# A change to a kernel

A Trainium2 kernel in raw Bass. Each change is traced through the code before it is run; then its result is given, and at the end why.

## The inputs

From the reference program:

~~~python
kernel_name = 'mk_dlrm_tower_d1_rec_r8_b840f8'
~~~

The reference program's inputs, by name, type and shape:

~~~text
dense_ctx: float32 [512, 16]
ids: int32 [512, 27]
tbl_0: float32 [12500, 128]
tbl_1: float32 [125000, 128]
tbl_2: float32 [1250, 128]
tbl_3: float32 [12500, 128]
tbl_4: float32 [12500, 128]
tbl_5: float32 [12500, 128]
tbl_6: float32 [1250, 128]
tbl_7: float32 [1000, 128]
tbl_8: float32 [1000, 128]
tbl_9: float32 [12500, 128]
tbl_10: float32 [1250, 128]
tbl_11: float32 [1250, 128]
tbl_12: float32 [12500, 128]
tbl_13: float32 [1250, 128]
tbl_14: float32 [1000, 128]
tbl_15: float32 [12500, 128]
tbl_16: float32 [1250, 128]
tbl_17: float32 [12500, 128]
tbl_18: float32 [1000, 128]
tbl_19: float32 [1250, 128]
tbl_20: float32 [1250, 128]
tbl_21: float32 [1000, 128]
tbl_22: float32 [1000, 128]
tbl_23: float32 [1250, 128]
tbl_24: float32 [1000, 128]
tbl_25: float32 [1000, 128]
tbl_26: float32 [1000, 128]
W_top1: float32 [3823, 512]
b_top1: float32 [512]
W_top2: float32 [512, 256]
b_top2: float32 [256]
W_top3: float32 [256, 1]
~~~

## The kernel

This version passes the check below. Lines that stand in the diff are not repeated here, as marked.

~~~python
import concourse.bass as bass
from concourse import mybir
from contextlib import ExitStack
P = 128
B, F, D = 512, 27, 128
# ... lines 6 to 38 stand in the diff
HALF = QUAD // 2
# ... lines 40 to 60 stand in the diff
    ctx = ExitStack()
    with ctx:
        def sb(name, shape, dt=fp32):
            return ctx.enter_context(nc.sbuf_tensor(name, shape, dt))
        def bank(name):
            return ctx.enter_context(nc.psum_tensor(name, [P, 512], fp32))
        def sem(name):
            return ctx.enter_context(nc.semaphore(name))
# ... lines 69 to 92 stand in the diff
        ids_float = w_lo[0:GF, HOT0 - 1, :]
# ... lines 94 to 108 stand in the diff
        lookup_copied = sem("lookup_copied")
        const_loaded = sem("const_loaded")
# ... lines 111 to 117 stand in the diff
        hi_ready = sem("hi_ready")
        split_ready = sem("split_ready")
        feature_summed = sem("feature_summed")
        w_loaded = [sem(f"w_loaded{i}") for i in range(W_SLOTS)]
        w_hi_ready = sem("w_hi_ready")
# ... lines 123 to 143 stand in the diff
            return range(*TURNS[n]) if n < len(TURNS) else range(0)
        def split_home(i, of):
            kind, k = SPLITS[i]
            return of[:, W0 + k, :] if kind == "t" else of[:, k, :]
        def raw_home(i):
            return w_raw[:, i % W_SLOTS, :]
        def ones(q):
            b = q % HOT_SLOTS
            return (w_hi, w_lo)[b // 6][:, HOT0 + b % 6, :]
# ... lines 153 to 173 stand in the diff
            def load_w(n):
                if n >= W_SLOTS:
                    sp.wait_ge(w_lo_ready, n - W_SLOTS + 1)
                dst = raw_home(n)
                kind, k = SPLITS[n]
                if kind == "t":
                    half = VC // 2 * D
                    src = tables[GX * GF + k // 2].rearrange("(p c) d -> p (c d)", p=P)[:, k % 2 * half:(k % 2 + 1) * half]
                elif k < F:
                    src = w1_emb[k * D:(k + 1) * D, :]
                elif k < NW:
                    src = w1_rest[(k - F) * P:(k - F + 1) * P, :]
                else:
                    dst = dst.rearrange("p (c n) -> p c n", c=2)
                    src = w2[(k - NW) * 2 * P:(k - NW + 1) * 2 * P, :].rearrange("(c k) n -> k c n", c=2)
# ... lines 189 to 213 stand in the diff
            nc.gpsimd.memset(ident[:], 0.0).then_inc(ident_zeroed, 1)
            pool.wait_ge(ident_zeroed, 1)
            nc.gpsimd.affine_select(out=ident[:], in_=ident[:], compare_op=ALU.not_equal, fill=1.0, base=0,
                                    pattern=[[-1, P]], channel_multiplier=1).then_inc(ident_ready, 1)
            nc.gpsimd.iota(table_row[:], pattern=[[1, VC]], base=0, channel_multiplier=VC,
                           allow_small_or_imprecise_dtypes=True).then_inc(rows_numbered, 1)
            pool.wait_ge(ids_loaded, 16)
            for i, n in enumerate(GATHERS):
                t, g = SEQ[n]
                if i >= ROW_SLOTS:
                    pool.wait_ge(transposed, i - ROW_SLOTS + 1)
                for c in range(GF):
                    f = g * GF + c
                    nc.gpsimd.indirect_dma_start(
                        out=rows[:, i % ROW_SLOTS, c, :], out_offset=None, in_=tables[f][:, :],
                        in_offset=bass.IndirectOffsetOnAxis(ap=idx[:, t, f:f + 1], axis=0),
                    ).then_inc(gathered[i % ROW_SLOTS], 16)
        @block.scalar
# ... lines 232 to 285 stand in the diff
                split_hi(n)
                for w in w_turn(n):
                    if w >= HI_AT_START:
# ... lines 289 to 321 stand in the diff
                                        ALU.subtract).then_inc(w_lo_ready, 1)
# ... lines 323 to 372 stand in the diff
            dve.wait_ge(look_ids_loaded, 16)
            nc.vector.tensor_copy(ids_float, ids_int).then_inc(look_ids_ready, 1)
            dve.wait_ge(rows_numbered, 1)
            for half in range(LO_AT_START):
                for q in range(half * VC // 2, (half + 1) * VC // 2):
                    build_ones(q)
                split_w_lo(half)
            for n in range(N):
                split(n)
                for w in w_turn(n):
                    if w >= LO_AT_START:
# ... lines 384 to 403 stand in the diff
                i = GATHERS.index(n)
                pe.wait_ge(gathered[i % ROW_SLOTS], 16 * GF * (i // ROW_SLOTS + 1))
                if i >= TR_BANKS:
                    pe.wait_ge(split_ready, GATHERS[i - TR_BANKS] + 1)
                for c in range(GF):
                    last = nc.tensor.transpose(tr_ps[i % TR_BANKS][:, c * P:(c + 1) * P], rows[:, i % ROW_SLOTS, c, :], ident[:])
                last.then_inc(transposed, 1)
            def look_up(q, low):
                c, k = divmod(q, VC)
                half, v = 2 * c + k // (VC // 2), slice(k % (VC // 2) * D, (k % (VC // 2) + 1) * D)
                if not low:
                    pe.wait_ge(ones_built, q + 1)
                pe.wait_ge(w_lo_ready if low else w_hi_ready, DONE["t", half])
                if c == 2 and k == 0:
                    pe.wait_ge(lookup_copied, 1)
                mm = nc.tensor.matmul(look_ps[c][:], (w_lo if low else w_hi)[:, W0 + half, v], ones(q),
                                      start=k == 0 and not low, stop=k == VC - 1 and low)
                if low:
# ... lines 422 to 504 stand in the diff
                if n in GATHERS:
                    transpose_group(n)
                for q in range(built(n - 2), built(n - 1)) if n else ():
                    for low in (False, True):
                        look_up(q, low)
# ... lines 510 to 539 stand in the diff
    from concourse.bass_utils import run_bass_kernel_spmd as run
    nc = bacc.Bacc("TRN2", target_bir_lowering=False, num_devices=1, dynamic_dma_scratch_size=SCRATCH)
    arrays = {}
    def dram(name, a):
        arrays[name] = a = np.ascontiguousarray(a)
        return nc.dram_tensor(name, a.shape, mybir.dt.from_np(a.dtype), kind="ExternalInput").ap()
    w1 = np.asarray(inputs["W_top1"])
    emb_rows, pairs = F * D, F * (F - 1) // 2
# ... lines 548 to 557 stand in the diff
        dram("ids_t_dram", np.asarray(inputs["ids"]).T),
        [dram(f"tbl_{f}_dram", inputs[f"tbl_{f}"]) for f in range(GX * GF)]
        + [dram(f"tbl_{f}_dram", np.concatenate([inputs[f"tbl_{f}"], np.zeros((V - len(inputs[f"tbl_{f}"]), D), w1.dtype)]))
           for f in range(GX * GF, F)],
# ... lines 562 to 574 stand in the diff
~~~

## The check

Each version is built for the chip and then run in the instruction-level simulator with its race detector on. The run must end, and the outputs must be finite and agree with the reference within bounds. A version can fail by a data race, a semaphore race, a deadlock, NaN or inf, wrong values, a read of memory that it has not written, or a refusal by the build. The simulator fills memory that was never written with NaN and refuses most reads of bytes that still belong to an earlier tile.

## Change 1, to the kernel above

~~~diff
--- before.py
+++ after.py
@@ -6,33 +6,37 @@
 NDENSE = 16
 H1, H2 = 512, 256
 T = B // P
+U = T // 2
+PB = 2 * P
 GF = 3
 G = F // GF
 ROW_SLOTS = 6
-TR_BANKS = 3
-W_SLOTS = 5
-SPLIT_SLOTS = 6
-SM_SLOTS = 2
+TR_BANKS = 2
+W_SLOTS = 8
+SPLIT_SLOTS = 3
 SCRATCH = 4096
-N = T * G
 GX = G - 1
 VC = 8
 V = VC * P
 CHUNKS = GF * VC
 HOT_SLOTS = 12
-SEQ = ((0, 0), (1, 0), (0, 1), (1, 1), (0, 2), (0, 3), (1, 2), (0, 4), (0, 5), (0, 6), (1, 3), (0, 7), (0, GX),
-       (1, 4), (1, 5), (1, GX), (1, 6), (1, 7))
-SEQ += tuple((t, g) for t in (2, 3) for g in (0, GX, 1, 2, 3, 4, 5, 6, 7))
+ORDER = ((0, 1, 2, 3, 4, 5, GX, 6, 7), (0, 1, 2, 3, 4, 5, 6, GX, 7))
+GROUPS = tuple((u, g) for u in range(U) for g in ORDER[u])
+SEQ = tuple((t, g) for u, g in GROUPS for t in ((None,) if g == GX else (2 * u, 2 * u + 1)))
+N = len(SEQ)
+GROUP_OF = tuple(i for i, (u, g) in enumerate(GROUPS) for _ in range(1 if g == GX else 2))
+END = tuple(max(n for n in range(N) if GROUP_OF[n] == i) for i in range(len(GROUPS)))
 FIRST = tuple(min(n for n in range(N) if SEQ[n][0] == t) for t in range(T))
 LAST = tuple(max(n for n in range(N) if SEQ[n][0] == t) for t in range(T))
 GATHERS = tuple(n for n in range(N) if SEQ[n][1] != GX)
-HELD = 11
+HELD = 6
 FIRST_HALF = 1
-BETWEEN = 3
-BLOCKS = ((0, 11), (11, 18), (18, 23), (23, 27))
-NZ = len(BLOCKS)
-AUX = 1 + NDENSE
-ROW0 = (0, 0, 0, AUX)
+KD = (F - 1) // 2
+NZ = 3
+FR = F // NZ
+PAIRS = FR * KD
+SPARE = P - PAIRS
+DENSE = ((2, PAIRS + 1, 0, SPARE - 1), (1, PAIRS, SPARE - 1, NDENSE - SPARE + 1))
 NW = F + NZ
 NA = NW + 2
 QUAD = 32
@@ -40,21 +44,24 @@
 ETI = P * F + QUAD - F
 W0 = NA - 2 * GF
 HOT0 = W0 - HOT_SLOTS // 2
-SPLITS, TURNS = (), ()
-for n_ in range(NA // 2):
-    more = (("t", 0), ("t", 1), ("w", 0), ("w", 1), ("w", 2), ("t", 2)) if n_ == 0 else (("w", 1 + 2 * n_), ("w", 2 + 2 * n_))
-    more += (("t", 2 + n_ // 2),) if n_ in (2, 4, 6) else ()
+W_ORDER = tuple(g * GF + c for g in ORDER[0] for c in range(GF)) + tuple(range(F, NA))
+HOT_FIRST = min(W_ORDER.index(k) for k in range(HOT0 - 1, NA))
+SPLITS = (("t", 0), ("t", 1), ("w", 0), ("w", 1), ("w", 2), ("t", 2))
+HI_AT_START, LO_AT_START = 5, 2
+TURNS = ((0, len(SPLITS)),)
+for n_ in range(1, (NA - 1) // 2 + 2):
+    more = tuple(("w", k) for k in W_ORDER[1 + 2 * n_:3 + 2 * n_])
+    more += (("t", 3 + n_ // 2),) if n_ in (1, 3, 5) else ()
     TURNS += ((len(SPLITS), len(SPLITS) + len(more)),)
     SPLITS += more
-HI_AT_START, LO_AT_START = 5, 2
 assert sorted(SPLITS) == [("t", i) for i in range(2 * GF)] + [("w", i) for i in range(NA)]
 DONE = {x: i + 1 for i, x in enumerate(SPLITS)}
-assert all(e * (e - a) + r <= P for (a, e), r in zip(BLOCKS, ROW0))
+ALL_SPLIT = len(TURNS) - 1
 def features_summed(n):
-    return min(GF * max(n, min(n + 1, 2)), GF * N - HELD)
+    return min(sum(min(GF, max(0, n - e) + (n > e)) for e in END), GF * len(GROUPS) - HELD)
 def built(n):
     return min(VC + 2 * (n + 1), CHUNKS)
-def build(nc, ids, ids_t, tables, w1_emb, w1_rest, w2, b2, w3, dense_t, scratch, out):
+def build(nc, ids, ids_t, tables, w1_emb, w1_rest, w2, b2_w3, dense_t, scratch, out):
     fp32, fp32r, u32, i32 = mybir.dt.float32, mybir.dt.float32r, mybir.dt.uint32, mybir.dt.int32
     ACT = mybir.ActivationFunctionType
     ALU = mybir.AluOpType
@@ -69,24 +76,23 @@
         idx = sb("idx", [P, T, F], u32)
         ident = sb("ident", [P, P])
         rows = sb("rows", [P, ROW_SLOTS, GF, D])
-        emb_hi = sb("emb_hi", [P, SPLIT_SLOTS, GF, P], fp32r)
-        emb_lo = sb("emb_lo", [P, SPLIT_SLOTS, GF, P], fp32r)
-        emb_sm = sb("emb_sm", [P, SM_SLOTS, ETI])
+        emb_hi = sb("emb_hi", [P, SPLIT_SLOTS, GF, 2, P], fp32r)
+        emb_lo = sb("emb_lo", [P, SPLIT_SLOTS, GF, 2, P], fp32r)
+        emb_sm = sb("emb_sm", [P, 2, ETI])
         w_hi = sb("w_hi", [P, NA, H1], fp32r)
         w_lo = sb("w_lo", [P, NA, H1], fp32r)
         w_raw = sb("w_raw", [P, W_SLOTS, H1])
-        dots = sb("dots", [P, F, QUAD])
-        h1 = w_raw[:, 0, :]
-        z = sb("z", [P, NZ, P])
-        z_hi = sb("z_hi", [P, NZ, P], fp32r)
-        z_lo = sb("z_lo", [P, NZ, P], fp32r)
-        b2_sb = sb("b2_sb", [P, H2])
-        w3_sb = sb("w3_sb", [P, H2])
-        h1t_hi = sb("h1t_hi", [P, H1 // P, P], fp32r)
-        h1t_lo = sb("h1t_lo", [P, H1 // P, P], fp32r)
-        h2 = sb("h2", [P, H2])
-        y = sb("y", [P, T])
-        y_t = w_raw[0:T, 1, 0:P]
+        late = w_raw[:].rearrange("p s n -> p (s n)")
+        h2 = late[:, 0:2 * PB].rearrange("p (m b) -> p m b", m=2)
+        z = late[:, 2 * PB:2 * PB + NZ * PB].rearrange("p (r t b) -> p r t b", r=NZ, t=2)
+        dots = late[:, 4 * H1:4 * H1 + F * QUAD].rearrange("p (g i) -> p g i", g=F)
+        y = late[0:1, 6 * H1:6 * H1 + B]
+        z_hi = sb("z_hi", [P, NZ, 2, P], fp32r)
+        z_lo = sb("z_lo", [P, NZ, 2, P], fp32r)
+        ends = sb("ends", [P, 4])
+        b2_sb, w3_sb = ends[:, 0:2], ends[:, 2:4]
+        h1t_hi = sb("h1t_hi", [P, 2, 2 * PB], fp32r)
+        h1t_lo = sb("h1t_lo", [P, 2, 2 * PB], fp32r)
         looked_up = sb("looked_up", [P, GF, B])
         ids_int = looked_up[0:GF, 0, :].bitcast(i32)
         one_row = w_hi[0:GF, HOT0 - 1, 0:GF * P]
@@ -94,15 +100,15 @@
         table_row = sb("table_row", [P, VC])
         tr_ps = [bank(f"tr_ps{i}") for i in range(TR_BANKS)]
         dot_ps = [bank(f"dot_ps{i}") for i in range(2)]
-        h1_ps = [bank(f"h1_ps{i}") for i in range(2)]
-        h2_ps = bank("h2_ps")
+        h1_ps = [[bank(f"h1_ps{u}{i}") for i in range(2)] for u in range(U)]
+        h2_ps = dot_ps
+        y_ps = dot_ps[0]
         look_ps = (dot_ps[0], dot_ps[1], dot_ps[0])
-        id_ps = (h2_ps, h1_ps[0], h1_ps[1])
+        id_ps = (h1_ps[1][0], h1_ps[1][1], h1_ps[1][0])
         ids_loaded = sem("ids_loaded")
         look_ids_loaded = sem("look_ids_loaded")
         look_ids_ready = sem("look_ids_ready")
         ids_spread = sem("ids_spread")
-        ids_copied = sem("ids_copied")
         rows_numbered = sem("rows_numbered")
         ones_built = sem("ones_built")
         ones_used = sem("ones_used")
@@ -111,7 +117,7 @@
         ident_zeroed = sem("ident_zeroed")
         ident_ready = sem("ident_ready")
         pads_ready = sem("pads_ready")
-        z_zeroed = sem("z_zeroed")
+        z_set = sem("z_set")
         gathered = [sem(f"gathered{i}") for i in range(ROW_SLOTS)]
         transposed = sem("transposed")
         emb_sm_ready = sem("emb_sm_ready")
@@ -123,21 +129,18 @@
         w_lo_ready = sem("w_lo_ready")
         dots_done = sem("dots_done")
         dots_copied = sem("dots_copied")
-        dots_stored = [sem(f"dots_stored{r}") for r in range(NZ)]
-        dense_loaded = sem("dense_loaded")
-        z_loaded = [sem(f"z_loaded{h}") for h in range(2)]
+        dots_stored = [sem(f"dots_stored{q}") for q in range(2)]
+        dense_loaded = [sem(f"dense_loaded{i}") for i in range(2)]
+        z_loaded = [sem(f"z_loaded{r}") for r in range(NZ)]
         z_hi_ready = sem("z_hi_ready")
         z_ready = sem("z_ready")
         h1_done = sem("h1_done")
-        h1_ready = sem("h1_ready")
-        h1t_done = sem("h1t_done")
         h1t_hi_ready = sem("h1t_hi_ready")
         h1t_ready = sem("h1t_ready")
         h2_done = sem("h2_done")
-        h2_out = sem("h2_out")
+        h2_ready = [sem(f"h2_ready{m}") for m in range(2)]
+        y_done = sem("y_done")
         y_ready = sem("y_ready")
-        y_t_done = sem("y_t_done")
-        y_t_ready = sem("y_t_ready")
         out_stored = sem("out_stored")
         block = ctx.enter_context(nc.Block())
         def w_turn(n):
@@ -153,21 +156,24 @@
         def values(n):
             t, g = SEQ[n]
             if g == GX:
-                return looked_up[:, :, t * P:(t + 1) * P]
+                u = GROUPS[GROUP_OF[n]][0]
+                return looked_up[:, :, u * PB:(u + 1) * PB]
             return tr_ps[GATHERS.index(n) % TR_BANKS][:, 0:GF * P].rearrange("p (f b) -> p f b", f=GF)
-        def h1t_ps(t, h):
-            return dot_ps[h][:, 0:H1 // 2] if t == T - 1 else h2_ps[:, h * H1 // 2:(h + 1) * H1 // 2]
-        def after(n, k):
-            return LAST.index(n - k) if n - k in LAST[:T - 1] else None
-        def store_dots(queue, r):
-            a, e = BLOCKS[r]
-            queue.dma_start(scratch[r], dots[:, a:e, :].rearrange("p g i -> p (g i)")).then_inc(dots_stored[r], 16)
-        def load_block(queue, r):
-            a, e = BLOCKS[r]
-            pairs, w = e * (e - a), (e - a) * QUAD
-            src = bass.AP(tensor=scratch[r].tensor, offset=0, ap=[[QUAD, pairs], [QUAD * w, 4], [1, QUAD]])
-            queue.dma_start(z[ROW0[r]:ROW0[r] + pairs, r, :].rearrange("p (j i) -> p j i", j=4),
-                            src).then_inc(z_loaded[r // 2], 16)
+        def part(n, of):
+            t, g = SEQ[n]
+            slot = of[:, GROUP_OF[n] % SPLIT_SLOTS, :, :, :]
+            return slot.rearrange("p f t b -> p f (t b)") if g == GX else slot[:, :, t % 2, :]
+        def after(n, k, of):
+            return LAST.index(n - k) if n - k in LAST and LAST.index(n - k) in of else None
+        def store_dots(queue, q):
+            v = slice(q * P // 2, (q + 1) * P // 2)
+            queue.dma_start(scratch[v, 0:F * QUAD], dots[v, :, :].rearrange("p g i -> p (g i)")).then_inc(dots_stored[q], 16)
+            queue.dma_start(scratch[v, F * QUAD:], dots[v, 0:KD, :].rearrange("p g i -> p (g i)")).then_inc(dots_stored[q], 16)
+        def load_pairs(queue, t, r, j):
+            w = (F + KD) * QUAD
+            src = bass.AP(tensor=scratch.tensor, offset=(j * QUAD + r * FR) * w + (r * FR + 1) * QUAD,
+                          ap=[[w + QUAD, FR], [QUAD, KD], [1, QUAD]])
+            queue.dma_start(z[0:PAIRS, r, t % 2, j * QUAD:(j + 1) * QUAD], src).then_inc(z_loaded[r], 16)
         @block.sync
         def _(sp):
             sp.dma_start(idx[:], ids.rearrange("(t p) f -> p t f", p=P)).then_inc(ids_loaded, 16)
@@ -189,25 +195,29 @@
                 sp.dma_start(dst, src).then_inc(w_loaded[n % W_SLOTS], 16)
             for n in range(len(SPLITS)):
                 load_w(n)
-            sp.dma_start(b2_sb[:], b2.partition_broadcast(P)).then_inc(const_loaded, 16)
-            sp.dma_start(w3_sb[:], w3.partition_broadcast(P)).then_inc(const_loaded, 16)
-            sp.wait_ge(z_zeroed, 2)
+            sp.dma_start(ends[:], b2_w3).then_inc(const_loaded, 16)
+            sp.wait_ge(z_set, 1)
             for t in range(T):
-                if t > 0:
-                    sp.wait_ge(z_ready, 2 * t)
-                sp.dma_start(z[1:AUX, NZ - 1, :], dense_t[:, t * P:(t + 1) * P]).then_inc(dense_loaded, 16)
+                if t >= 2:
+                    sp.wait_ge(z_ready, NZ * (t - 1))
+                for r, row, first, many in DENSE:
+                    sp.dma_start(z[row:row + many, r, t % 2, :],
+                                 dense_t[first:first + many, t * P:(t + 1) * P]).then_inc(dense_loaded[t % 2], 16)
                 sp.wait_ge(dots_copied, 2 * (t + 1))
                 if t > 0:
-                    for h in range(2):
-                        sp.wait_ge(z_loaded[h], 32 * t)
-                mine = range(NZ) if t < T - 1 else (0, 2)
-                for r in mine:
-                    store_dots(nc.sync, r)
-                for r in mine:
-                    sp.wait_ge(dots_stored[r], 16 * (t + 1))
-                    load_block(nc.sync, r)
-            sp.wait_ge(y_t_ready, 1)
-            sp.dma_start(out, y_t).then_inc(out_stored, 16)
+                    for r in range(NZ):
+                        sp.wait_ge(z_loaded[r], 64 * t)
+                mine = range(2) if t < T - 1 else range(1)
+                for q in mine:
+                    store_dots(nc.sync, q)
+                for q in mine:
+                    sp.wait_ge(dots_stored[q], 32 * (t + 1))
+                for r in range(NZ):
+                    for q in mine:
+                        load_pairs(nc.sync, t, r, 2 * q)
+                        load_pairs(nc.sync, t, r, 2 * q + 1)
+            sp.wait_ge(y_ready, U)
+            sp.dma_start(out, y).then_inc(out_stored, 16)
             sp.wait_ge(out_stored, 16)
         @block.gpsimd
         def _(pool):
@@ -232,54 +242,49 @@
         def _(act):
             def sample_major(n):
                 t, g = SEQ[n]
+                cols = slice(g * GF, (g + 1) * GF)
                 if g == GX:
                     act.wait_ge(lookup_copied, GF)
-                else:
-                    act.wait_ge(transposed, GATHERS.index(n) + 1)
-                if n == FIRST[t] and t >= SM_SLOTS:
-                    act.wait_ge(dots_done, 2 * (t - SM_SLOTS + 1))
-                dst = emb_sm[:, t % SM_SLOTS, 0:P * F].rearrange("p (b f) -> p b f", f=F)[:, :, g * GF:(g + 1) * GF]
+                    for of in range(2):
+                        dst = emb_sm[:, of, 0:P * F].rearrange("p (b f) -> p b f", f=F)[:, :, cols]
+                        src = values(n)[:, :, of * P:(of + 1) * P]
+                        nc.scalar.activation(dst, src.rearrange("p f b -> p b f"), ACT.Copy).then_inc(emb_sm_ready, 1)
+                    return
+                act.wait_ge(transposed, GATHERS.index(n) + 1)
+                if n == FIRST[t] and t >= 2:
+                    act.wait_ge(dots_done, 2 * (t - 1))
+                dst = emb_sm[:, t % 2, 0:P * F].rearrange("p (b f) -> p b f", f=F)[:, :, cols]
                 nc.scalar.activation(dst, values(n).rearrange("p f b -> p b f"), ACT.Copy).then_inc(emb_sm_ready, 1)
             def split_hi(n):
-                if n >= SPLIT_SLOTS:
-                    act.wait_ge(feature_summed, GF * (n - SPLIT_SLOTS + 1))
-                nc.scalar.activation(emb_hi[:, n % SPLIT_SLOTS, :, :], values(n), ACT.Copy).then_inc(hi_ready, 1)
+                if GROUP_OF[n] >= SPLIT_SLOTS:
+                    act.wait_ge(feature_summed, GF * (GROUP_OF[n] - SPLIT_SLOTS + 1))
+                nc.scalar.activation(part(n, emb_hi), values(n), ACT.Copy).then_inc(hi_ready, 1)
             def split_w_hi(i):
                 act.wait_ge(w_loaded[i % W_SLOTS], 16 * (i // W_SLOTS + 1))
-                if SPLITS[i] == ("w", HOT0 - 1):
-                    act.wait_ge(ids_spread, GF)
-                if SPLITS[i] == ("w", HOT0):
+                if SPLITS[i] == ("w", W_ORDER[HOT_FIRST]):
                     act.wait_ge(ones_used, CHUNKS)
                 nc.scalar.activation(split_home(i, w_hi), raw_home(i), ACT.Copy).then_inc(w_hi_ready, 1)
             def copy_lookup(c):
                 act.wait_ge(ones_used, VC * (c + 1))
                 nc.scalar.activation(looked_up[:, c, :], look_ps[c][:], ACT.Copy).then_inc(lookup_copied, 1)
-            def finish_h1(t):
-                act.wait_ge(h1_done, 2 * (t + 1))
-                if t == 0:
-                    act.wait_ge(w_lo_ready, len(SPLITS))
-                if t > 0:
-                    act.wait_ge(h1t_done, 2 * t)
-                for h in range(2):
-                    v = slice(h * H1 // 2, (h + 1) * H1 // 2)
-                    nc.scalar.activation(h1[:, v], h1_ps[t % 2][:, v], ACT.Relu).then_inc(h1_ready, 1)
-            def split_h1t_hi(t):
-                if t > 0:
-                    act.wait_ge(h2_done, t)
-                for h in range(2):
-                    act.wait_ge(h1t_done, 2 * t + h + 1 if t == T - 1 else 2 * (t + 1))
-                    nc.scalar.activation(h1t_hi[:, 2 * h:2 * h + 2, :].rearrange("p c b -> p (c b)"),
-                                         h1t_ps(t, h), ACT.Copy).then_inc(h1t_hi_ready, 1)
+            def split_h1t_hi(u):
+                if u > 0:
+                    act.wait_ge(h2_done, 2 * u)
+                for i in range(2):
+                    act.wait_ge(h1_done, 2 * u + i + 1)
+                    nc.scalar.activation(h1t_hi[:, i, :], h1_ps[u][i][:], ACT.Relu).then_inc(h1t_hi_ready, 1)
+            def finish_h2(u):
+                act.wait_ge(h2_done, 2 * u + 1)
+                if u == 0:
+                    act.wait_ge(const_loaded, 16)
+                else:
+                    act.wait_ge(y_done, u)
+                nc.scalar.activation(h2[:, 0, :], h2_ps[0][:, 0:PB], ACT.Relu, bias=b2_sb[:, 0:1]).then_inc(h2_ready[0], 1)
+            def finish_y(u):
+                act.wait_ge(y_done, u + 1)
+                nc.scalar.activation(y[:, u * PB:(u + 1) * PB], y_ps[0:1, 0:PB], ACT.Copy).then_inc(y_ready, 1)
             nc.scalar.dma_start(ids_int, ids_t[GX * GF:F, :]).then_inc(look_ids_loaded, 16)
-            def copy_ids(c):
-                act.wait_ge(ids_spread, c + 1)
-                nc.scalar.activation(looked_up[:, c, :], id_ps[c][:], ACT.Copy).then_inc(ids_copied, 1)
-            copy_ids(0)
-            split_w_hi(0)
-            split_w_hi(1)
-            copy_ids(1)
-            copy_ids(2)
-            for w in range(2, HI_AT_START):
+            for w in range(HI_AT_START):
                 split_w_hi(w)
             for n in range(N):
                 sample_major(n)
@@ -289,33 +294,30 @@
                         split_w_hi(w)
                 if n in (1, 5, 9):
                     copy_lookup(n // 4)
-                if after(n, 6) is not None:
-                    finish_h1(after(n, 6))
-                if after(n, 7) is not None:
-                    split_h1t_hi(after(n, 7))
+                if n == LAST[1] + 6:
+                    split_h1t_hi(0)
+                if n == LAST[1] + 7:
+                    finish_h2(0)
+                if n == LAST[1] + 8:
+                    finish_y(0)
             act.wait_ge(dots_copied, 2 * T)
-            for h in range(2):
-                act.wait_ge(z_loaded[h], 32 * (T - 1))
+            for r in range(NZ):
+                act.wait_ge(z_loaded[r], 64 * (T - 1))
             store_dots(nc.scalar, 1)
-            store_dots(nc.scalar, 3)
-            act.wait_ge(z_ready, 2 * (T - 1))
-            for r in (1, 3):
-                act.wait_ge(dots_stored[r], 16 * T)
-                load_block(nc.scalar, r)
-            finish_h1(T - 1)
-            split_h1t_hi(T - 1)
-            act.wait_ge(y_t_done, 1)
-            nc.scalar.activation(y_t, tr_ps[0][0:T, 0:P], ACT.Copy).then_inc(y_t_ready, 1)
+            act.wait_ge(dots_stored[1], 32 * T)
+            for r in range(NZ):
+                load_pairs(nc.scalar, T - 1, r, 2)
+                load_pairs(nc.scalar, T - 1, r, 3)
+            split_h1t_hi(1)
+            finish_h2(1)
+            finish_y(1)
         @block.vector
         def _(dve):
-            nc.vector.memset(z[:], 0.0).then_inc(z_zeroed, 1)
-            dve.wait_ge(z_zeroed, 1)
-            nc.vector.memset(z[0:1, NZ - 1, :], 1.0).then_inc(z_zeroed, 1)
             nc.vector.memset(emb_sm[:, :, P * F:ETI], 0.0).then_inc(pads_ready, 1)
             def split(n):
                 dve.wait_ge(hi_ready, n + 1)
-                nc.vector.tensor_tensor(emb_lo[:, n % SPLIT_SLOTS, :, :], values(n),
-                                        emb_hi[:, n % SPLIT_SLOTS, :, :].bitcast(fp32), ALU.subtract).then_inc(split_ready, 1)
+                nc.vector.tensor_tensor(part(n, emb_lo), values(n), part(n, emb_hi).bitcast(fp32),
+                                        ALU.subtract).then_inc(split_ready, 1)
             def split_w_lo(i):
                 dve.wait_ge(w_hi_ready, i + 1)
                 nc.vector.tensor_tensor(split_home(i, w_lo), raw_home(i), split_home(i, w_hi).bitcast(fp32),
@@ -323,50 +325,46 @@
             def build_ones(q):
                 c, k = divmod(q, VC)
                 if k == 0:
-                    dve.wait_ge(ids_copied, c + 1)
+                    dve.wait_ge(ids_spread, c + 1)
                 if q >= HOT_SLOTS:
                     dve.wait_ge(ones_used, q - HOT_SLOTS + 1)
-                nc.vector.tensor_scalar(out=ones(q), in0=looked_up[:, c, :], scalar1=table_row[:, k:k + 1],
+                nc.vector.tensor_scalar(out=ones(q), in0=id_ps[c][:], scalar1=table_row[:, k:k + 1],
                                         scalar2=None, op0=ALU.is_equal).then_inc(ones_built, 1)
             def copy_dots(t):
                 if t > 0:
-                    for r in range(NZ):
-                        dve.wait_ge(dots_stored[r], 16 * t)
+                    for q in range(2):
+                        dve.wait_ge(dots_stored[q], 32 * t)
                 for h in range(2):
                     dve.wait_ge(dots_done, 2 * t + h + 1)
                     nc.vector.tensor_copy(
                         dots[:, :, h * HALF:(h + 1) * HALF],
                         dot_ps[h][:, 0:HALF * F].rearrange("p (i g) -> p g i", g=F)).then_inc(dots_copied, 1)
-            def split_z(t, h):
-                dve.wait_ge(z_loaded[h], 32 * (t + 1))
-                if h == 1:
-                    dve.wait_ge(dense_loaded, 16 * (t + 1))
-                if t > 0:
-                    dve.wait_ge(h1_done, 2 * t)
-                v = slice(2 * h, 2 * h + 2)
-                nc.vector.tensor_copy(z_hi[:, v, :], z[:, v, :]).then_inc(z_hi_ready, 1)
-                dve.wait_ge(z_hi_ready, 2 * t + h + 1)
-                nc.vector.tensor_tensor(z_lo[:, v, :], z[:, v, :], z_hi[:, v, :].bitcast(fp32),
-                                        ALU.subtract).then_inc(z_ready, 1)
-            def split_h1t_lo(t):
-                if t > 0:
-                    dve.wait_ge(h2_done, t)
-                for h in range(2):
-                    hi = h1t_hi[:, 2 * h:2 * h + 2, :].rearrange("p c b -> p (c b)")
-                    lo = h1t_lo[:, 2 * h:2 * h + 2, :].rearrange("p c b -> p (c b)")
-                    dve.wait_ge(h1t_hi_ready, 2 * t + h + 1 if t == T - 1 else 2 * (t + 1))
-                    nc.vector.tensor_tensor(lo, h1t_ps(t, h), hi.bitcast(fp32),
-                                            ALU.subtract).then_inc(h1t_ready, 1)
-            def finish(t):
-                dve.wait_ge(h2_done, t + 1)
-                if t == 0:
-                    dve.wait_ge(const_loaded, 32)
+            def split_z(t):
+                dve.wait_ge(dense_loaded[t % 2], 32 * (t // 2 + 1))
+                if t >= 2:
+                    dve.wait_ge(h1_done, 2)
+                for r in range(NZ):
+                    dve.wait_ge(z_loaded[r], 64 * (t + 1))
+                    nc.vector.tensor_copy(z_hi[:, r, t % 2, :], z[:, r, t % 2, :]).then_inc(z_hi_ready, 1)
+                    dve.wait_ge(z_hi_ready, NZ * t + r + 1)
+                    nc.vector.tensor_tensor(z_lo[:, r, t % 2, :], z[:, r, t % 2, :],
+                                            z_hi[:, r, t % 2, :].bitcast(fp32), ALU.subtract).then_inc(z_ready, 1)
+            def split_h1t_lo(u):
+                if u > 0:
+                    dve.wait_ge(h2_done, 2 * u)
+                for i in range(2):
+                    dve.wait_ge(h1t_hi_ready, 2 * u + i + 1)
+                    nc.vector.scalar_tensor_tensor(out=h1t_lo[:, i, :], in0=h1_ps[u][i][:], scalar=0.0,
+                                                   in1=h1t_hi[:, i, :].bitcast(fp32), op0=ALU.max,
+                                                   op1=ALU.subtract).then_inc(h1t_ready, 1)
+            def finish_h2(u):
+                dve.wait_ge(h2_done, 2 * u + 2)
+                if u == 0:
+                    dve.wait_ge(const_loaded, 16)
                 else:
-                    dve.wait_ge(y_ready, t)
-                nc.vector.tensor_tensor(h2[:], h2_ps[:, 0:H2], b2_sb[:], ALU.add).then_inc(h2_out, 1)
-                dve.wait_ge(h2_out, t + 1)
-                nc.vector.scalar_tensor_tensor(out=h2[:], in0=h2[:], scalar=0.0, in1=w3_sb[:], op0=ALU.max,
-                                               op1=ALU.mult, accum_out=y[:, t:t + 1]).then_inc(y_ready, 1)
+                    dve.wait_ge(y_done, u)
+                nc.vector.tensor_scalar(out=h2[:, 1, :], in0=h2_ps[1][:, 0:PB], scalar1=b2_sb[:, 1:2], scalar2=0.0,
+                                        op0=ALU.add, op1=ALU.max).then_inc(h2_ready[1], 1)
             dve.wait_ge(ident_ready, 1)
             nc.vector.tensor_copy(one_row.rearrange("k (c m) -> k c m", c=GF),
                                   ident[0:GF, 0:GF].unsqueeze(2).to_broadcast([GF, GF, P])).then_inc(look_ids_ready, 1)
@@ -384,20 +382,22 @@
                         split_w_lo(w)
                 for q in range(built(n - 1), built(n)):
                     build_ones(q)
-                if after(n, 2) is not None:
-                    copy_dots(after(n, 2))
-                if after(n, 5) is not None:
-                    split_z(after(n, 5), 0)
-                    split_z(after(n, 5), 1)
-                if after(n, 7) is not None:
-                    split_h1t_lo(after(n, 7))
-                if after(n, 9) is not None:
-                    finish(after(n, 9))
+                if n == ALL_SPLIT:
+                    dve.wait_ge(w_lo_ready, len(SPLITS))
+                    nc.vector.memset(z, 1.0).then_inc(z_set, 1)
+                if after(n, 1, range(T - 1)) is not None:
+                    copy_dots(after(n, 1, range(T - 1)))
+                if after(n, 4, range(2)) is not None:
+                    split_z(after(n, 4, range(2)))
+                if n == LAST[1] + 6:
+                    split_h1t_lo(0)
+                if n == LAST[1] + 7:
+                    finish_h2(0)
             copy_dots(T - 1)
-            split_z(T - 1, 0)
-            split_z(T - 1, 1)
-            split_h1t_lo(T - 1)
-            finish(T - 1)
+            split_z(T - 2)
+            split_z(T - 1)
+            split_h1t_lo(1)
+            finish_h2(1)
         @block.tensor
         def _(pe):
             def transpose_group(n):
@@ -422,83 +422,91 @@
                     mm.then_inc(ones_used, 1)
             def spread_ids(c):
                 nc.tensor.matmul(id_ps[c][:], one_row[:, c * P:(c + 1) * P], ids_float, start=True, stop=True).then_inc(ids_spread, 1)
-            def product(t, m, hi, lo, w, start, stop):
-                return nc.tensor.matmul(h1_ps[t % 2][:], lo if m == 2 else hi, (w_lo if m == 1 else w_hi)[:, w, :],
-                                        start=start and m == 0, stop=stop and m == 2)
+            def product(u, i, half, m, w, hi, lo, start, stop):
+                q = 2 * i + half
+                return nc.tensor.matmul(h1_ps[u][i][:, half * PB:(half + 1) * PB],
+                                        (w_lo if m == 1 else w_hi)[:, w, q * P:(q + 1) * P], lo if m == 2 else hi,
+                                        start=start and m == 0 and half == 0, stop=stop and m == 2 and half == 1)
             def sum_feature(k):
-                n, c = divmod(k, GF)
-                t, g = SEQ[n]
+                s, c = divmod(k, GF)
+                u, g = GROUPS[s]
                 if c == 0:
-                    pe.wait_ge(split_ready, n + 1)
-                if t == 0:
+                    pe.wait_ge(split_ready, END[s] + 1)
+                if u == 0:
                     pe.wait_ge(w_lo_ready, DONE["w", g * GF + c])
-                if n == FIRST[t] and c == 0 and t > 1:
-                    pe.wait_ge(h1_ready, 2 * (t - 1))
-                for m in range(3):
-                    last = product(t, m, emb_hi[:, n % SPLIT_SLOTS, c, :], emb_lo[:, n % SPLIT_SLOTS, c, :],
-                                   g * GF + c, n == FIRST[t] and c == 0, False)
+                hi = emb_hi[:, s % SPLIT_SLOTS, c, :, :].rearrange("p t b -> p (t b)")
+                lo = emb_lo[:, s % SPLIT_SLOTS, c, :, :].rearrange("p t b -> p (t b)")
+                for i in range(2):
+                    for half in range(2):
+                        for m in range(3):
+                            last = product(u, i, half, m, g * GF + c, hi, lo, c == 0 and g == ORDER[u][0], False)
                 last.then_inc(feature_summed, 1)
             def interact(t, h):
                 if h == 0:
-                    pe.wait_ge(emb_sm_ready, LAST[t] + 1)
+                    pe.wait_ge(emb_sm_ready, LAST[t] + 1 + sum(SEQ[n][1] == GX for n in range(LAST[t])))
                 if t > 0:
                     pe.wait_ge(dots_copied, 2 * (t - 1) + h + 1)
                 else:
                     pe.wait_ge(lookup_copied, GF)
+                if t == 2 and h == 0:
+                    pe.wait_ge(y_ready, 1)
                 for i in range(HALF):
                     for j in range(4):
                         b = (QUAD * j + h * HALF + i) * F
                         last = nc.tensor.matmul(dot_ps[h][QUAD * j:QUAD * (j + 1), i * F:(i + 1) * F],
-                                                emb_sm[:, t % SM_SLOTS, b:b + QUAD], emb_sm[:, t % SM_SLOTS, b:b + F],
+                                                emb_sm[:, t % 2, b:b + QUAD], emb_sm[:, t % 2, b:b + F],
                                                 start=True, stop=True)
                 last.then_inc(dots_done, 1)
-            def sum_pairs_and_dense(t):
-                if t == 0:
+            def sum_pairs_and_dense(u):
+                if u == 0:
                     pe.wait_ge(w_lo_ready, DONE["w", NW - 1])
-                for h in range(2):
-                    pe.wait_ge(z_ready, 2 * t + h + 1)
-                    for r in (2 * h, 2 * h + 1):
-                        for m in range(3):
-                            last = product(t, m, z_hi[:, r, :], z_lo[:, r, :], F + r, False, r == NZ - 1)
+                for i in range(2):
+                    for r in range(NZ):
+                        if i == 0:
+                            pe.wait_ge(z_ready, NZ * (2 * u + 1) + r + 1)
+                        hi = z_hi[:, r, :, :].rearrange("p t b -> p (t b)")
+                        lo = z_lo[:, r, :, :].rearrange("p t b -> p (t b)")
+                        for half in range(2):
+                            for m in range(3):
+                                last = product(u, i, half, m, F + r, hi, lo, False, r == NZ - 1)
                     last.then_inc(h1_done, 1)
-            def transpose_h1(t):
-                if t > 0:
-                    pe.wait_ge(h2_out, t)
-                for h in range(2):
-                    pe.wait_ge(h1_ready, 2 * t + h + 1)
-                    for c in range(2):
-                        q = 2 * h + c
-                        last = nc.tensor.transpose(h1t_ps(t, h)[:, c * P:(c + 1) * P], h1[:, q * P:(q + 1) * P], ident[:])
-                    last.then_inc(h1t_done, 1)
-            def second_layer(t):
-                if t == 0:
+            def second_layer(u):
+                if u == 0:
                     pe.wait_ge(w_lo_ready, len(SPLITS))
-                if t < T - 1:
-                    pe.wait_ge(h1t_ready, 2 * (t + 1))
-                def part(m, c):
-                    v = slice(c % 2 * H2, (c % 2 + 1) * H2)
-                    return nc.tensor.matmul(h2_ps[:, 0:H2], (h1t_lo if m == 2 else h1t_hi)[:, c, :],
-                                            (w_lo if m == 1 else w_hi)[:, NW + c // 2, v],
-                                            start=c == 0 and m == 0, stop=c == H1 // P - 1 and m == 2)
-                for h in range(2):
-                    pe.wait_ge(h1t_hi_ready, 2 * t + h + 1)
-                    for c in (2 * h, 2 * h + 1):
-                        part(0, c)
-                        part(1, c)
-                for h in range(2):
-                    pe.wait_ge(h1t_ready, 2 * t + h + 1)
-                    for c in (2 * h, 2 * h + 1):
-                        last = part(2, c)
-                last.then_inc(h2_done, 1)
+                if u == 0:
+                    pe.wait_ge(dots_copied, 4)
+                def part(c, m, x, start, stop):
+                    v = slice(c % 2 * H2 + m * P, c % 2 * H2 + (m + 1) * P)
+                    h = slice(c % 2 * PB, (c % 2 + 1) * PB)
+                    return nc.tensor.matmul(h2_ps[m][:, 0:PB], (w_lo if x == 1 else w_hi)[:, NW + c // 2, v],
+                                            (h1t_lo if x == 2 else h1t_hi)[:, c // 2, h], start=start, stop=stop)
+                for i in range(2):
+                    pe.wait_ge(h1t_hi_ready, 2 * u + i + 1)
+                    for c in (2 * i, 2 * i + 1):
+                        for m in range(2):
+                            part(c, m, 0, c == 0, False)
+                            part(c, m, 1, False, False)
+                    pe.wait_ge(h1t_ready, 2 * u + i + 1)
+                    for m in range(2):
+                        for c in (2 * i, 2 * i + 1):
+                            last = part(c, m, 2, False, c == 3)
+                        if i == 1:
+                            last.then_inc(h2_done, 1)
+            def third_layer(u):
+                for m in range(2):
+                    pe.wait_ge(h2_ready[m], u + 1)
+                    last = nc.tensor.matmul(y_ps[0:1, 0:PB], w3_sb[:, m:m + 1], h2[:, m, :], start=m == 0, stop=m == 1)
+                last.then_inc(y_done, 1)
             def look_up_half(half):
                 for low in (False, True):
                     for q in range(half * VC // 2, (half + 1) * VC // 2):
                         look_up(q, low)
             pe.wait_ge(look_ids_ready, 2)
-            for c in range(GF):
-                spread_ids(c)
+            spread_ids(0)
+            spread_ids(1)
             look_up_half(0)
             look_up_half(1)
+            spread_ids(2)
             pe.wait_ge(ident_ready, 1)
             summed = 0
             for n in range(N):
@@ -510,30 +518,26 @@
                 for k in range(summed, features_summed(n)):
                     sum_feature(k)
                     summed = k + 1
-                for h in range(2):
-                    if after(n, 1 + h) is not None:
-                        if n == LAST[0] + 1:
-                            pe.wait_ge(pads_ready, 1)
-                        interact(after(n, 1 + h), h)
-                if after(n, 6) is not None:
-                    sum_pairs_and_dense(after(n, 6))
-                if after(n, 7) is not None:
-                    transpose_h1(after(n, 7))
-                if after(n, 8) is not None:
-                    second_layer(after(n, 8))
+                if after(n, 0, range(T - 1)) is not None:
+                    if n == LAST[0]:
+                        pe.wait_ge(pads_ready, 1)
+                    for h in range(2):
+                        interact(after(n, 0, range(T - 1)), h)
+                if n == LAST[1] + 6:
+                    sum_pairs_and_dense(0)
+                if n == LAST[1] + 7:
+                    second_layer(0)
+                if n == LAST[1] + 8:
+                    third_layer(0)
             for k in range(summed, summed + FIRST_HALF):
                 sum_feature(k)
-            interact(T - 1, 0)
-            for k in range(summed + FIRST_HALF, summed + FIRST_HALF + BETWEEN):
+            for h in range(2):
+                interact(T - 1, h)
+            for k in range(summed + FIRST_HALF, GF * len(GROUPS)):
                 sum_feature(k)
-            interact(T - 1, 1)
-            for k in range(summed + FIRST_HALF + BETWEEN, N * GF):
-                sum_feature(k)
-            sum_pairs_and_dense(T - 1)
-            transpose_h1(T - 1)
-            second_layer(T - 1)
-            pe.wait_ge(y_ready, T)
-            nc.tensor.matmul(tr_ps[0][0:T, 0:P], y[:], ident[:], start=True, stop=True).then_inc(y_t_done, 1)
+            sum_pairs_and_dense(1)
+            second_layer(1)
+            third_layer(1)
 def kernel(**inputs):
     import numpy as np
     import concourse.bacc as bacc
@@ -548,10 +552,11 @@
     pair_row = np.full((F, F), -1)
     pair_row[np.triu_indices(F, k=1)] = np.arange(pairs)
     rest = np.full((NZ, P), -1)
-    for r, (a, e) in enumerate(BLOCKS):
-        rest[r, ROW0[r]:ROW0[r] + e * (e - a)] = pair_row[:e, a:e].reshape(-1)
-    rest[NZ - 1, 1:AUX] = pairs + np.arange(NDENSE)
-    rest[NZ - 1, 0] = pairs + NDENSE
+    f, k = np.arange(F)[:, None], np.arange(1, KD + 1)[None, :]
+    rest[:, :PAIRS] = pair_row[np.minimum(f, (f + k) % F), np.maximum(f, (f + k) % F)].reshape(NZ, PAIRS)
+    for r, row, first, many in DENSE:
+        rest[r, row:row + many] = pairs + first + np.arange(many)
+    rest[NZ - 1, PAIRS] = pairs + NDENSE
     below = np.concatenate([w1[emb_rows:], np.asarray(inputs["b_top1"])[None, :], np.zeros((1, H1), w1.dtype)])
     args = [
         dram("ids_dram", np.asarray(inputs["ids"]).view(np.uint32)),
@@ -562,13 +567,12 @@
         dram("w1_emb_dram", w1[:emb_rows]),
         dram("w1_rest_dram", below[rest.reshape(-1)]),
         dram("w2_dram", inputs["W_top2"]),
-        dram("b2_dram", np.asarray(inputs["b_top2"])),
-        dram("w3_dram", np.asarray(inputs["W_top3"]).reshape(H2)),
+        dram("b2_w3_dram", np.concatenate([np.asarray(inputs["b_top2"]).reshape(2, P),
+                                           np.asarray(inputs["W_top3"]).reshape(2, P)]).T),
         dram("dense_t_dram", np.asarray(inputs["dense_ctx"]).T),
-        [nc.dram_tensor(f"scratch{r}_dram", (P, (e - a) * QUAD), mybir.dt.float32, kind="Internal").ap()
-         for r, (a, e) in enumerate(BLOCKS)],
+        nc.dram_tensor("scratch_dram", (P, (F + KD) * QUAD), mybir.dt.float32, kind="Internal").ap(),
     ]
     out = nc.dram_tensor("out_dram", (B, 1), mybir.dt.float32, kind="ExternalOutput").ap()
-    build(nc, *args, out.rearrange("(t p) o -> t (p o)", p=P))
+    build(nc, *args, out.rearrange("b o -> o b"))
     r = run(nc, [arrays], core_ids=[0])
     return r.results[0]["out_dram"]
~~~

### Trace

1. The diff in its order.
 - Constants: samples pair into `U=2` blocks of 256; `TR_BANKS` 3→2, `W_SLOTS` 5→8, `SPLIT_SLOTS` 6→3 (now per group), a new `SEQ`, `NZ` 4→3, and circulant pair rows.
 - `SPLITS`/`TURNS` follow `W_ORDER`.
 - Buffers: `h2`, `z`, `dots`, `y` become views of `w_raw`; `ends` carries b2 and w3; `h1_ps` takes four banks; `h2_ps`/`y_ps` alias `dot_ps`; `id_ps` aliases `h1_ps[1]`.
 - Semaphores: `ids_copied`, `h1_ready`, `h1t_done`, `h2_out`, `y_t_*` go; `z_set`, `h2_ready`, `y_done` come; `z_loaded` is per block, `dots_stored` per half, `dense_loaded` per slot.
 - SP: new store, pair-load and dense loops.
 - ACT: GX writes both samples, h1 comes out already transposed, y is copied.
 - DVE: ones read PSUM, late memset, new `split_z`.
 - PE: weight-stationary products, a third layer, new turns.
 - Host: weight rows, b2/w3, scratch, output view.

2. Tables by hand. Each u has 17 entries, so N=34. n=0..11 are (0,0),(1,0)...(1,5), 12 is GX, 13..16 are groups 6 and 7, 17..30 are groups 0..6, 31 is GX, 32 and 33 are group 7. LAST=(15,16,32,33). END=1,3,5,7,9,11,12,14,16,18,...,30,31,33. NW=30, NA=32, W0=26, HOT0=20. SPLITS holds 6+29+3=38 entries, with t3, t4, t5 in turns 1, 3, 5. TURNS has 17 entries, so `ALL_SPLIT`=16. The sorted assert holds.

3. Space in bytes: 432+512+9216 (rows)+18432 (emb)+27688+131072 (w)+16384 (raw)+6144 (z split)+16+8192 (h1t)+6144+32 = 224264. The former sum is 224648, with 135168 for w and 10240 for raw, and it was allocated. The new total is smaller, and 229376−4096=225280 also holds it. PSUM: 2+2+4=8 banks.

4. Does a hot slot get overwritten early? Ones live in rows 20..25, table splits in 26..31, `one_row`/`ids_float` in row 19. The first of weights 19..31 in `W_ORDER` is 24 (index 18, turn 8). `act.wait_ge(ones_used, CHUNKS)` guards it and ACT's later splits follow it; DVE follows through `w_hi_ready`. PE finishes q=22,23 at n=8, before any need of turn 8, and DVE built them at n=7. No cycle.

5. `spread_ids(2)` rewrites `h1_ps[1][0]`, which DVE reads for q=0..7. The lookups before it waited `ones_built` up to 8, so those reads are over. `h1_ps[1]` is next written by group 9, after PE waited `ones_built` 24. Each `build_ones` has one PSUM tensor and an SBUF scalar, which is legal.

6. Can w_raw views clash with weights? `h2` covers floats 0..511, `z` 512..1279, `dots` 2048..2911, `y` 3072..3583, all disjoint. `dve.wait_ge(w_lo_ready, len(SPLITS))` precedes both the memset and `copy_dots(0)` at n=16. ACT writes h2 only after `h2_done`, behind PE's own wait on all 38. Dense loads wait `z_set`.

7. Split slots: at n=6 (group 3) ACT needs `feature_summed` 3, reached by PE at n=3. At n=17 (group 9) it needs 21: group 6 ends at 12, reached at n=14. At n=32 it needs 45: group 14 ends at 28, reached at n=30, below the cap of 48. The tail sums 48..53. Transpose banks wait `split_ready` of two gathers back, so every ACT and DVE read has ended.

8. Emb counts: GX increments twice. t=0 needs 16+1=17, t=1 18, t=2 33+2=35, t=3 36; all match. Slots for t=2, 3 wait `dots_done` 2 and 4, produced by PE at n=15 and 16. Interact(1) waits on DVE's copy at n=16, which needs only interact(0).

9. `product` puts two column halves in one bank, and only half 0 starts. The Trainium skill's PSUM page says `first_mm` clears the whole bank's bits; a later matmul without it overwrites where the bit is clear. Half 1's first write follows half 0's start with bits clear, on columns 256..511, and afterwards both accumulate. `stop` is set only in half 1; that page reports `last_mm` has no observable effect. Results and finiteness hold.

10. Pair loading: scratch row j*32+f, column block f+1+k, with k=0..12. The largest block is 39 in a row of 40, and blocks 27..39 repeat blocks 0..12 from the second store. The host's `(f + k) % F` with k from 1 matches in order, and 27*13=351 pairs are complete. Dense rows 118..127 of r=2 and 117..122 of r=1 match `rest`; row 117 of r=2 keeps 1.0 for the bias; spare rows meet zero weights.

11. The destination is [117,32] and the source [9,13,32]. Is that legal? Element counts agree (3744) and each side is a legal pattern, partitions from dim 0. The Trainium skill's DMA page chooses the engine count from both sides' slowest dims separately and measures copies with the sides split differently, so the hardware accepts it. Whether the builder demands equal shapes is not shown; this remains a small doubt.

12. z chain: t=0 stores, waits 32 per half, then loads 64 per r. t=1 waits `z_loaded` 64 before rewriting scratch. t=2 waits `z_ready` 3 before slot 0, t=3 waits 6. DVE waits `dots_stored` 32*t before rewriting dots. In the last turn SP and ACT both wait `z_loaded` 192 before storing, and rows 0..63 and 64..127 stay apart. ACT lost its `z_ready` wait: does slot 1 have a reader left? ACT waited `h1_done` 2 at n=22, and PE reached that after `z_ready` 6. Closed.

13. `split_z(2)` rewrites z_hi slot 0 after `h1_done` 2. Products for u=0 wait z_ready 4..6, for u=1 10..12. `h1t_hi` and `h1t_lo` for u=1 wait `h2_done` 2. ACT reads each h1 bank before DVE through `h1t_hi_ready`, so no shared-bank read.

14. Aliased banks: `second_layer(0)` waits `dots_copied` 4, made by DVE at n=17. `third_layer` waits both `h2_ready`, so ACT has left bank 0 before y is written there. Interact(2) waits `y_ready` 1; bank 1 was released by `h2_ready[1]`. For u=1, z_ready 12 follows copy_dots(3) on DVE. `h2` rewrites wait `y_done` 1.

15. Mid-kernel turns: PE n=22 products need DVE n=20; ACT n=22 gives h1t_hi, DVE n=22 h1t_lo; PE n=23 the second layer; ACT and DVE n=23 h2; PE n=24 y. From ACT and DVE, PE transposes there need only splits two gathers back. No cycle. SP's `y_ready` 2 is met by both `finish_y`.

16. Layout: h1 block q=2i+half sits at `h1t[:, i, half*256:]`; w2 block c uses c//2 and c%2 in both operands. `ends` columns 0,1 are b2 halves and 2,3 w3 halves; PE's w3 read follows ACT's and DVE's const wait. Output is [1,512] on both sides.

17. The riskiest new access is z, h2 and dots inside the weight staging, closed by the `w_lo_ready` wait for 38 splits. No certain fault stands; the leftover doubts are builder shape checks on the pair DMA and an unstopped half bank. The forecast is a pass.

Verdict before the run: it passes the check (chance of passing: 85 in 100).

### Result

The version passed the check.

## Why change 1 passed

A near version failed with a data race:

~~~text
RaceCondition: Single-core race (core 0)
WRITE(scratch_dram) without proper synchronization with prior op READ(scratch_dram) that updates z_loaded0 to 16, but this WRITE only waited on z_loaded0 >= 0. Both are SDMA packets (numbered per (queue, engine) ring, over the whole run, in the order their producers registered them): prior is packets on HWDGE queue of SP (qSPDynamicHW) engines 0,1,2,3,4,5,6,7,8 (#46 on engine 0); current is packets on HWDGE queue of SP (qSPDynamicHW) engines 0,1,2,3,4,5,6,7,8,9,10,11,12,13,14,15 (#60 on engine 0): the two DMAs spray these bytes over their engines differently (or the simulator does not know whi [cut]
[cut]
~~~

From that version to this one:

~~~diff
--- before.py
+++ after.py
@@ -131,5 +131,5 @@
         dots_copied = sem("dots_copied")
         dots_stored = [sem(f"dots_stored{q}") for q in range(2)]
-        dense_loaded = sem("dense_loaded")
+        dense_loaded = [sem(f"dense_loaded{i}") for i in range(2)]
         z_loaded = [sem(f"z_loaded{r}") for r in range(NZ)]
         z_hi_ready = sem("z_hi_ready")
@@ -203,6 +203,9 @@
                 for r, row, first, many in DENSE:
                     sp.dma_start(z[row:row + many, r, t % 2, :],
-                                 dense_t[first:first + many, t * P:(t + 1) * P]).then_inc(dense_loaded, 16)
+                                 dense_t[first:first + many, t * P:(t + 1) * P]).then_inc(dense_loaded[t % 2], 16)
                 sp.wait_ge(dots_copied, 2 * (t + 1))
+                if t > 0:
+                    for r in range(NZ):
+                        sp.wait_ge(z_loaded[r], 64 * t)
                 mine = range(2) if t < T - 1 else range(1)
                 for q in mine:
@@ -299,4 +302,6 @@
                     finish_y(0)
             act.wait_ge(dots_copied, 2 * T)
+            for r in range(NZ):
+                act.wait_ge(z_loaded[r], 64 * (T - 1))
             store_dots(nc.scalar, 1)
             act.wait_ge(dots_stored[1], 32 * T)
@@ -336,5 +341,5 @@
                         dot_ps[h][:, 0:HALF * F].rearrange("p (i g) -> p g i", g=F)).then_inc(dots_copied, 1)
             def split_z(t):
-                dve.wait_ge(dense_loaded, 32 * (t + 1))
+                dve.wait_ge(dense_loaded[t % 2], 32 * (t // 2 + 1))
                 if t >= 2:
                     dve.wait_ge(h1_done, 2)
@@ -422,5 +427,5 @@
                 return nc.tensor.matmul(h1_ps[u][i][:, half * PB:(half + 1) * PB],
                                         (w_lo if m == 1 else w_hi)[:, w, q * P:(q + 1) * P], lo if m == 2 else hi,
-                                        start=start and m == 0 and half == 0, stop=stop and m == 2)
+                                        start=start and m == 0 and half == 0, stop=stop and m == 2 and half == 1)
             def sum_feature(k):
                 s, c = divmod(k, GF)
~~~

The place most likely to break is the reuse of `scratch` across samples. All four turns of `t` share one DRAM tensor. `store_dots` rewrites it while the previous turn's `load_pairs` may still be reading it.

In this version SP runs `sp.wait_ge(z_loaded[r], 64 * t)` for each of the three r before it stores. 64 is four j loads of 16, so at t=1 every t=0 read has landed. ACT, which stores half 1 in the last turn, waits `64 * (T - 1)` = 192 in the same way.

The near version lacks both waits. Its message names a WRITE of `scratch_dram` that waited only on `z_loaded0 >= 0`, against a READ that updates `z_loaded0` to 16. That is likely the t=1 store against the first t=0, r=0 load. At t=1, `dots_copied` shows that DVE filled `dots`; it says nothing about scratch reads.

Sharing the SP queue does not help here. The message puts the read on engines 0 to 8 and the write on 0 to 15. This fits the DMA page's rule for the engine count: 9 divides both 117 and 9, and 16 divides 64. That page also says nothing orders DMAs across engines and that the completion semaphore is the ordering available. The rule comes from the message and that page.

The trace in hindsight. The forecast was right. Step 12 decided it: "t=1 waits `z_loaded` 64 before rewriting scratch", and 192 in the last turn on both queues. Step 17 ranked the `w_raw` views as riskiest, while the near run shows the exposed spot was scratch reuse.

Step 11 is false in "so the hardware accepts it". The page's measured copies with the two sides split differently are DRAM-to-DRAM cases over the descriptor limit, which timed out; they do not support a DRAM-to-SBUF load of [9,13,32] into [117,32]. The conclusion there was a guess.

The pass settles both open doubts for the build and simulator: that DMA's shapes and the half bank without its own `stop`. The pass settles neither for the chip (not run).

To carry over. When several samples share one DRAM scratch tensor, check that each queue waits for the full completion count of the earlier loads before its next store, because the same issuing queue orders a later write after an earlier read only within one engine's ring, and the loads and the store may be spread over the engines differently.
